# A change to a kernel

A Trainium2 kernel in Tile for eight cores. Each change is traced through the code before it is run; then its result is given, and at the end why.

## The inputs

From the reference program:

~~~python
kernel_name = 'mk_adaln_d1_jaxref_r4_254cea'
~~~

The reference program's inputs, by name, type and shape, before any split over the cores:

~~~text
L0_attn_x: bfloat16 [4, 2048, 256]
L0_attn_qkv_w: bfloat16 [256, 768]
L0_attn_qkv_b: bfloat16 [768]
L0_attn_out_w: bfloat16 [256, 256]
L0_attn_out_b: bfloat16 [256]
L0_ffn_gate_w: bfloat16 [16, 256]
L0_ffn_gate_bias: bfloat16 [16]
L0_ffn_w1: bfloat16 [16, 192, 256]
L0_ffn_w2: bfloat16 [16, 256, 192]
L0_ffn_w3: bfloat16 [16, 192, 256]
L0_ffn_ws1: bfloat16 [192, 256]
L0_ffn_ws2: bfloat16 [256, 192]
L0_ffn_ws3: bfloat16 [192, 256]
L0_c: bfloat16 [4, 256]
L0_wmod: bfloat16 [256, 1536]
~~~

## The kernel

This version passes the check below.

~~~python
import numpy as np
import ml_dtypes
from concourse import mybir
import concourse.bass as bass
BF = mybir.dt.bfloat16
F32 = mybir.dt.float32
I32 = mybir.dt.int32
ACT = mybir.ActivationFunctionType
OP = mybir.AluOpType
AX = mybir.AxisListType
B, T, D = 4, 2048, 256
H, HD = 16, 16
E, I = 16, 192
NCH = 4
MT = 26
FREE = 256
def input_shard_spec():
    ab = ("core_a", "core_b")
    return {"L0_attn_x": (ab, None, None), "L0_c": (ab, None)}
def _tables():
    bf = ml_dtypes.bfloat16
    inv = 1.0 / 10000.0 ** (np.arange(0, HD, 2, dtype=np.float32) / HD)
    fr = np.arange(T, dtype=np.float32)[:, None] * inv[None, :].astype(np.float32)
    rope = np.concatenate([np.sin(fr), np.cos(fr)], -1).astype(np.float32)
    S = rope[:, 0::2].T
    C = rope[:, 1::2].T
    C16 = np.concatenate([C, C], 0)
    S16 = np.concatenate([S, S], 0)
    tab = np.zeros((2, 128, 2, T), np.float32)
    mask = np.zeros((2, 128, 64), np.float32)
    for par in range(2):
        perm = np.concatenate(
            [np.concatenate([t * 128 + par * 64 + np.arange(64), t * 128 + (1 - par) * 64 + np.arange(64)]) for t in range(16)]
        )
        tab[par, :, 0] = np.tile(C16[:, perm], (8, 1))
        tab[par, :, 1] = np.tile(S16[:, perm], (8, 1))
        p = np.arange(64)
        mask[par, :64] = (p[:, None] <= p[None, :]).astype(np.float32)
        mask[par, 64:] = float(par)
    p = np.arange(128)
    cols = np.stack(
        [(p // 16) % 2 == 0, (p // 16) % 2 == 1, p % 32 == 16, p % 32 == 0], 1
    ).astype(np.float32)
    misc = np.zeros((128, 136), np.float32)
    misc[:, :128] = np.eye(128)
    misc[:, 128:136] = (p[:, None] // 16) == np.arange(8)[None, :]
    return tab.astype(bf), mask.astype(bf), cols, misc.astype(bf), np.eye(128, dtype=np.float32)
def kernel(tc, ins, outs):
    nc = tc.nc
    out = outs[0]
    x = ins["L0_attn_x"]
    tab, mask, cols, misc, ident32 = _tables()
    tab_d = nc.inline_tensor(tab, name="ropetab")
    mask_d = nc.inline_tensor(mask, name="masktab")
    cols_d = nc.inline_tensor(cols, name="colstab")
    misc_d = nc.inline_tensor(misc, name="misctab")
    id32_d = nc.inline_tensor(ident32, name="ident32tab")
    idx16 = np.zeros((128, 2, 16), np.int32)
    idx16[:] = 15 - np.arange(16)[None, None, :]
    idx4 = np.zeros((128, 8), np.int32)
    idx4[:] = 3 - (np.arange(8) % 4)[None, :]
    idx_d = nc.inline_tensor(np.concatenate([idx16.reshape(128, 32), idx4], 1), name="idxtab")
    comb_d = [nc.dram_tensor(f"comb_dram{c}", [E, 256], BF) for c in range(NCH)]
    from contextlib import ExitStack
    with ExitStack() as st:
        const = st.enter_context(tc.sbuf_pool(name="const", bufs=1))
        wk = st.enter_context(tc.sbuf_pool(name="wk", bufs=2))
        pp = st.enter_context(tc.sbuf_pool(name="pp", bufs=4))
        rp = st.enter_context(tc.sbuf_pool(name="rp", bufs=8))
        ps_s = st.enter_context(tc.psum_pool(name="ps_s", bufs=2))
        ps_a = st.enter_context(tc.psum_pool(name="ps_a", bufs=1))
        ps_y = st.enter_context(tc.psum_pool(name="ps_y", bufs=1))
        ps_g = st.enter_context(tc.psum_pool(name="ps_g", bufs=2))
        def gu(shape, dt, name):
            return ps_g.tile(shape, dt, name=name, tag="gu")
        pid = nc.sync.partition_id()
        par = nc.sync.snap(pid % 2)
        opar = nc.sync.snap(1 - par)
        def raw(shape, name):
            return rp.tile(shape, BF, name=name, tag="raw")
        xt = [raw([128, 4, D], f"xt{c}") for c in range(NCH)]
        xv = x[:, :, :].rearrange("b (t two i) d -> (b two) i t d", two=2, i=64)
        c_col = const.tile([128, 2], BF, name="c_col")
        nc.scalar.dma_start(out=c_col[:], in_=ins["L0_c"][0, :].rearrange("(k p) -> p k", p=128))
        wqkv = [raw([128, 768], f"wqkv{k}") for k in range(2)]
        wmod = const.tile([128, 2, 1536], BF, name="wmod")
        nc.sync.dma_start(out=xt[0][0:64], in_=xv[bass.ds(par, 1), :, 0:4, :])
        nc.sync.dma_start(out=xt[0][64:128], in_=xv[bass.ds(opar, 1), :, 0:4, :])
        nc.scalar.dma_start(out=wmod[:], in_=ins["L0_wmod"][:, :].rearrange("(k p) n -> p k n", p=128))
        for k in range(2):
            nc.scalar.dma_start(out=wqkv[k][:], in_=ins["L0_attn_qkv_w"][128 * k : 128 * k + 128, :])
        miscs = const.tile([128, 136], BF, name="miscs")
        nc.gpsimd.dma_start(out=miscs[:], in_=misc_d[:, :])
        identb = miscs[:, 0:128]
        colc = const.tile([128, 4], F32, name="colc")
        nc.gpsimd.dma_start(out=colc[:], in_=cols_d[:, :])
        brow = const.tile([1, 768], BF, name="brow")
        nc.gpsimd.dma_start(out=brow[:], in_=ins["L0_attn_qkv_b"][:].rearrange("(o n) -> o n", o=1))
        rtab = const.tile([128, 2, T], BF, name="rtab")
        tv = tab_d[:, :, :, :]
        nc.sync.dma_start(out=rtab[:, :, 0:512], in_=tv[bass.ds(par, 1), :, :, 0:512])
        for c in range(1, NCH):
            nc.sync.dma_start(out=xt[c][0:64], in_=xv[bass.ds(par, 1), :, 4 * c : 4 * c + 4, :])
            nc.sync.dma_start(out=xt[c][64:128], in_=xv[bass.ds(opar, 1), :, 4 * c : 4 * c + 4, :])
        maskt = const.tile([128, 64], BF, name="maskt")
        nc.sync.dma_start(out=maskt[:], in_=mask_d[:, :, :][bass.ds(par, 1), :, :])
        nc.sync.dma_start(out=rtab[:, :, 512:], in_=tv[bass.ds(par, 1), :, :, 512:])
        xo = const.tile([128, 8, D], BF, name="xo")
        xo_v = x[:, :, :].rearrange("b (cq tt two i) d -> (b two) tt i cq d", two=2, i=64, tt=2)
        for tt in range(2):
            nc.sync.dma_start(out=xo[64 * tt : 64 * tt + 64], in_=xo_v[bass.ds(par, 1), tt, :, :, :])
        wo_raw = const.tile([128, 2, D], BF, name="wo_raw")
        nc.gpsimd.dma_start(out=wo_raw[:], in_=ins["L0_attn_out_w"][:, :].rearrange("(k p) n -> p k n", p=128))
        obrow = const.tile([1, D], BF, name="obrow")
        nc.gpsimd.dma_start(out=obrow[:], in_=ins["L0_attn_out_b"][:].rearrange("(o n) -> o n", o=1))
        gw_raw = const.tile([16, D], BF, name="gw_raw")
        nc.gpsimd.dma_start(out=gw_raw[:], in_=ins["L0_ffn_gate_w"][:, :])
        gb16 = const.tile([128, E], BF, name="gb16")
        nc.gpsimd.dma_start(out=gb16[:], in_=ins["L0_ffn_gate_bias"][:].rearrange("(o n) -> o n", o=1).broadcast_to([128, E]))
        id32 = const.tile([128, 128], F32, name="id32")
        nc.gpsimd.dma_start(out=id32[:], in_=id32_d[:, :])
        idxt = const.tile([128, 40], I32, name="idxt")
        nc.gpsimd.dma_start(out=idxt[:], in_=idx_d[:, :])
        KE = const.tile([128, 2, T], BF, name="KE")
        KO = const.tile([128, 2, T], BF, name="KO")
        QE = const.tile([128, 2, 1024], BF, name="QE")
        QO = const.tile([128, 2, 1024], BF, name="QO")
        V = const.tile([128, 16, H, 17], BF, name="V")
        w1T = const.tile([128, 2, MT * 128], BF, name="w1T")
        w3T = const.tile([128, 2, MT * 128], BF, name="w3T")
        w2T = const.tile([128, MT, D], BF, name="w2T")
        nc.gpsimd.memset(V[:, :, :, 16:17], 1.0)
        ones1 = const.tile([1, 128], BF, name="ones1")
        nc.vector.memset(ones1[:], 1.0)
        mhalf = const.tile([128, 16], F32, name="mhalf")
        nc.gpsimd.memset(mhalf[:], -0.5)
        ctan = const.tile([128, 2], F32, name="ctan")
        nc.scalar.activation(ctan[:], c_col[:], ACT.Tanh, scale=0.5)
        csil = const.tile([128, 2], BF, name="csil")
        chalf = const.tile([128, 2], F32, name="chalf")
        nc.vector.tensor_scalar(out=chalf[:], in0=c_col[:], scalar1=0.5, scalar2=None, op0=OP.mult)
        nc.vector.scalar_tensor_tensor(out=csil[:], in0=ctan[:], scalar=1.0, in1=chalf[:], op0=OP.add, op1=OP.mult)
        csb = const.tile([128, 2, 128], BF, name="csb")
        nc.vector.tensor_copy(out=csb[:], in_=csil[:].unsqueeze(2).broadcast_to([128, 2, 128]))
        mps = gu([128, 12], F32, "mps")
        for j in range(12):
            for k in range(2):
                nc.tensor.matmul(mps[:, j : j + 1], lhsT=wmod[:, k, 128 * j : 128 * j + 128], rhs=csil[:, k : k + 1], start=(k == 0), stop=(k == 1))
        modc = const.tile([128, 12], F32, name="modc")
        nc.vector.tensor_copy(out=modc[:], in_=mps[:])
        opc = const.tile([128, 12], F32, name="opc")
        nc.vector.tensor_scalar(out=opc[:], in0=modc[:], scalar1=1.0, scalar2=None, op0=OP.add)
        sab = const.tile([128, 2], BF, name="sab")
        nc.vector.tensor_copy(out=sab[:], in_=modc[:, 0:2])
        Wp = [raw([128, 4, 256], f"Wp{k}") for k in range(2)]
        bp = const.tile([1, 4, 256], BF, name="bp")
        engs = [nc.vector, nc.scalar]
        def perm(dst, src, eng_i):
            s = src.rearrange("p (h j two) -> p h two j", h=H, two=2)
            da = dst[:, 0, :].rearrange("p (h two j) -> p h two j", h=H, two=2)
            db = dst[:, 1, :].rearrange("p (h two j) -> p h two j", h=H, two=2)
            if eng_i == 0:
                nc.vector.tensor_copy(out=da, in_=s)
                nc.vector.tensor_scalar(out=db[:, :, 0, :], in0=s[:, :, 1, :], scalar1=-1.0, scalar2=None, op0=OP.mult)
                nc.vector.tensor_copy(out=db[:, :, 1, :], in_=s[:, :, 0, :])
            else:
                nc.scalar.copy(da, s)
                nc.scalar.mul(db[:, :, 0, :], s[:, :, 1, :], -1.0)
                nc.scalar.copy(db[:, :, 1, :], s[:, :, 0, :])
        for k in range(2):
            for qk in range(2):
                perm(Wp[k][:, 2 * qk : 2 * qk + 2, :], wqkv[k][:, 256 * qk : 256 * qk + 256], k)
        for qk in range(2):
            perm(bp[:, 2 * qk : 2 * qk + 2, :], brow[:, 256 * qk : 256 * qk + 256], qk)
        bps = gu([128, 10], F32, "bps")
        for j in range(10):
            for k in range(2):
                lw = Wp[k][:, j // 2, 128 * (j % 2) : 128 * (j % 2) + 128] if j < 8 else wqkv[k][:, 512 + 128 * (j - 8) : 640 + 128 * (j - 8)]
                nc.tensor.matmul(bps[:, j : j + 1], lhsT=lw, rhs=sab[:, k : k + 1], start=(k == 0), stop=False)
            lb = bp[:, j // 2, 128 * (j % 2) : 128 * (j % 2) + 128] if j < 8 else brow[:, 512 + 128 * (j - 8) : 640 + 128 * (j - 8)]
            nc.tensor.matmul(bps[:, j : j + 1], lhsT=lb, rhs=ones1[:, 0:1], start=False, stop=True)
        bcol = const.tile([128, 10], F32, name="bcol")
        nc.vector.tensor_copy(out=bcol[:], in_=bps[:])
        bvb = const.tile([128, 2], BF, name="bvb")
        nc.vector.tensor_copy(out=bvb[:], in_=bcol[:, 8:10])
        Ws = const.tile([128, 2, 4, 256], BF, name="Ws")
        Wv = const.tile([128, 2, 256], BF, name="Wv")
        for k in range(2):
            nc.vector.tensor_scalar(out=Ws[:, k], in0=Wp[k][:], scalar1=opc[:, 2 + k : 3 + k], scalar2=None, op0=OP.mult)
            nc.vector.tensor_scalar(out=Wv[:, k], in0=wqkv[k][:, 512:768], scalar1=opc[:, 2 + k : 3 + k], scalar2=None, op0=OP.mult)
        eps5 = 1e-5
        def proj(c):
            xn = wk.tile([128, 4, D], BF, name="xn")
            mv = wk.tile([128, 4, 2], F32, name="mv")
            for t in range(4):
                s6 = wk.tile([128, 6], F32, name="s6")
                nc.vector.bn_stats(out=s6[:], in_=xt[c][:, t, :])
                nc.vector.bn_aggr(out=mv[:, t, :], in_=s6[:])
            ve = wk.tile([128, 4], F32, name="ve")
            nc.vector.tensor_scalar(out=ve[:], in0=mv[:, :, 1], scalar1=eps5, scalar2=None, op0=OP.add)
            rs = wk.tile([128, 4], F32, name="rs")
            nc.gpsimd.tensor_tensor(out=rs[:], in0=ve[:], in1=mhalf[:, 0:4], op=OP.pow)
            yield
            for t in range(4):
                nc.vector.tensor_scalar(out=xn[:, t, :], in0=xt[c][:, t, :], scalar1=mv[:, t, 0:1], scalar2=rs[:, t : t + 1], op0=OP.subtract, op1=OP.mult)
            yield
            tp = gu([128, 2, 4, 128], BF, "tp")
            for t in range(4):
                for k in range(2):
                    nc.tensor.transpose(tp[:, k, t, :], xn[:, t, 128 * k : 128 * k + 128], identb)
            cs = slice(512 * c, 512 * c + 512)
            xnT = wk.tile([128, 2, 4, 128], BF, name="xnT")
            nc.vector.tensor_copy(out=xnT[:], in_=tp[:])
            yield
            own = xnT
            rto = rtab[:, :, cs].rearrange("p s (t f) -> p s t f", t=4)
            for g in range(2):
                q1 = gu([128, 2, 4, 64], F32, "q1")
                for ab in range(2):
                    for k in range(2):
                        nc.tensor.matmul(q1[:, ab], lhsT=Ws[:, k, ab, 128 * g : 128 * g + 128], rhs=own[:, k, :, 0:64], start=(k == 0), stop=(k == 1))
                ta = wk.tile([128, 2, 256], BF, name="ta_q")
                for ab in range(2):
                    nc.vector.scalar_tensor_tensor(
                        out=ta[:, ab].rearrange("p (t f) -> p t f", t=4), in0=q1[:, ab], scalar=bcol[:, 2 * ab + g : 2 * ab + g + 1],
                        in1=rto[:, ab, :, 0:64], op0=OP.add, op1=OP.mult)
                qs = wk.tile([128, 256], BF, name="qs")
                nc.vector.tensor_tensor(out=qs[:], in0=ta[:, 0], in1=ta[:, 1], op=OP.add)
                nc.vector.tensor_scalar(out=QE[:, g, 256 * c : 256 * c + 256], in0=qs[:], scalar1=colc[:, 0:1], scalar2=None, op0=OP.mult)
                nc.vector.tensor_scalar(out=QO[:, g, 256 * c : 256 * c + 256], in0=qs[:], scalar1=colc[:, 1:2], scalar2=None, op0=OP.mult)
                yield
                ta = wk.tile([128, 2, 512], BF, name="ta_k")
                for ab in range(2):
                    k1 = gu([128, 512], F32, "k1")
                    for k in range(2):
                        nc.tensor.matmul(k1[:], lhsT=Ws[:, k, 2 + ab, 128 * g : 128 * g + 128], rhs=xnT[:, k].rearrange("p t f -> p (t f)"), start=(k == 0), stop=(k == 1))
                    nc.vector.scalar_tensor_tensor(
                        out=ta[:, ab], in0=k1[:], scalar=bcol[:, 4 + 2 * ab + g : 5 + 2 * ab + g], in1=rtab[:, ab, cs], op0=OP.add, op1=OP.mult)
                    yield
                ks = wk.tile([128, 512], BF, name="ks")
                nc.vector.tensor_tensor(out=ks[:], in0=ta[:, 0], in1=ta[:, 1], op=OP.add)
                nc.vector.tensor_scalar(out=KE[:, g, cs], in0=ks[:], scalar1=colc[:, 0:1], scalar2=colc[:, 2:3], op0=OP.mult, op1=OP.add)
                nc.vector.tensor_scalar(out=KO[:, g, cs], in0=ks[:], scalar1=colc[:, 1:2], scalar2=colc[:, 3:4], op0=OP.mult, op1=OP.add)
                yield
            for t2 in range(2):
                vp = gu([128, 2, 256], F32, "vp")
                for t in range(2):
                    tt = 4 * c + 2 * t2 + t
                    for k in range(2):
                        nc.tensor.matmul(vp[:, t], lhsT=xnT[:, k, 2 * t2 + t, :], rhs=Wv[:, k, :], start=(k == 0), stop=(k == 1))
                    nc.vector.tensor_copy(out=V[:, tt, :, 0:16], in_=vp[:, t].rearrange("p (h d) -> p h d", h=H))
                yield
        gab = const.tile([128, 2, D], F32, name="gab")
        Wo = const.tile([128, 2, D], BF, name="Wo")
        obg = const.tile([1, D], BF, name="obg")
        gwT = const.tile([128, 2, E], F32, name="gwT")
        def wprep_small():
            gp = gu([128, 2, D], F32, "gp")
            for j, off in ((0, 512), (1, 1280)):
                for k in range(2):
                    nc.tensor.matmul(gp[:, j], lhsT=csb[:, k, :], rhs=wmod[:, k, off : off + 256], start=(k == 0), stop=(k == 1))
            sg = wk.tile([128, 2, D], F32, name="sg", tag="yg")
            ag = wk.tile([128, 2, D], F32, name="ag", tag="yg")
            nc.vector.tensor_scalar(out=sg[:], in0=gp[:], scalar1=0.0, scalar2=2.0, op0=OP.is_ge, op1=OP.mult)
            nc.vector.tensor_scalar(out=sg[:], in0=sg[:], scalar1=-1.0, scalar2=None, op0=OP.add)
            nc.vector.tensor_tensor(out=ag[:], in0=sg[:], in1=gp[:], op=OP.mult)
            nc.vector.scalar_tensor_tensor(out=gab[:], in0=ag[:], scalar=0.25, in1=sg[:], op0=OP.max, op1=OP.mult)
            nc.vector.tensor_tensor(out=Wo[:], in0=wo_raw[:], in1=gab[:, 0:1, :].broadcast_to([128, 2, D]), op=OP.mult)
            yield
            op = gu([1, D], F32, "op")
            for k in range(2):
                nc.tensor.matmul(op[:], lhsT=bvb[:, k : k + 1], rhs=wo_raw[:, k, :], start=(k == 0), stop=False)
            nc.tensor.matmul(op[:], lhsT=ones1[:, 0:1], rhs=obrow[:], start=False, stop=True)
            nc.vector.tensor_tensor(out=obg[:], in0=op[:], in1=gab[0:1, 0, :], op=OP.mult)
            gt = gu([128, 2, E], BF, "gt")
            for k in range(2):
                nc.tensor.transpose(gt[:, k, :], gw_raw[:, 128 * k : 128 * k + 128], miscs[0:16, 0:16])
            nc.vector.tensor_copy(out=gwT[:], in_=gt[:])
            yield
        groups = [(0, 6), (6, 6), (12, 6), (18, 6), (24, 2)]
        def load_rows(w, ws, m0, n, name):
            r = raw([128, 6, D], name)
            if m0 < 24:
                nc.gpsimd.dma_start(out=r[:], in_=ins[w][:, :, :].flatten_outer_dims()[128 * m0 : 128 * (m0 + n), :].rearrange("(m p) h -> p m h", p=128))
            else:
                nc.gpsimd.memset(r[64:128, 1, :], 0.0)
                nc.gpsimd.dma_start(out=r[:, 0, :], in_=ins[ws][0:128, :])
                nc.gpsimd.dma_start(out=r[0:64, 1, :], in_=ins[ws][128:192, :])
            return r
        def load_cols(m0, n, name):
            r = raw([128, 2, 768], name)
            if m0 < 24:
                e0 = m0 * 128 // I
                for k in range(2):
                    nc.gpsimd.dma_start(
                        out=r[:, k, :].rearrange("p (e i) -> p e i", i=I),
                        in_=ins["L0_ffn_w2"][e0 : e0 + 4, 128 * k : 128 * k + 128, :].rearrange("e p i -> p e i"))
            else:
                nc.gpsimd.memset(r[:, :, I:256], 0.0)
                for k in range(2):
                    nc.gpsimd.dma_start(out=r[:, k, 0:I], in_=ins["L0_ffn_ws2"][128 * k : 128 * k + 128, :])
            return r
        def wprep():
            for m0, n in groups:
                r1 = load_rows("L0_ffn_w1", "L0_ffn_ws1", m0, n, "r1")
                r3 = load_rows("L0_ffn_w3", "L0_ffn_ws3", m0, n, "r3")
                r2 = load_cols(m0, n, "r2")
                for h in range(0, n, 3):
                    hn = min(3, n - h)
                    for dst, r in ((w1T, r1), (w3T, r3)):
                        tp = gu([128, 2, 3, 128], BF, "tp")
                        for i in range(hn):
                            for k in range(2):
                                nc.tensor.transpose(tp[:, k, i, :], r[:, h + i, 128 * k : 128 * k + 128], identb)
                        nc.vector.tensor_copy(out=dst[:, :, 128 * (m0 + h) : 128 * (m0 + h + hn)].rearrange("p k (i f) -> p k i f", i=hn), in_=tp[:, :, 0:hn, :])
                        yield
                    tp = gu([128, 3, 2, 128], BF, "tp")
                    for i in range(hn):
                        for k in range(2):
                            nc.tensor.transpose(tp[:, i, k, :], r2[:, k, 128 * (h + i) : 128 * (h + i) + 128], identb)
                    src = tp[:, 0:hn].rearrange("p i k f -> p i (k f)")
                    if m0 < 24:
                        nc.vector.tensor_copy(out=w2T[:, m0 + h : m0 + h + hn, :], in_=src)
                    else:
                        nc.vector.tensor_scalar(out=w2T[:, m0 + h : m0 + h + hn, :], in0=src, scalar1=0.5, scalar2=None, op0=OP.mult)
                    yield
        attn_t = {}
        def attn_units(c):
            units = []
            for g in range(2):
                for par_h, KX, QX in ((0, KE, QE), (1, KO, QO)):
                    for r0 in (0, 2):
                        hs = [(r0, 2 * r0 + par_h), (r0 + 1, 2 * (r0 + 1) + par_h)]
                        first = par_h == 0 and r0 == 0
                        last = par_h == 1 and r0 == 2
                        for kt in range(0, 4 * c, 2):
                            units.append((g, KX, QX, hs, "full", kt, first and kt == 0, False))
                        units.append((g, KX, QX, hs, "d02", 4 * c, first and c == 0, False))
                        units.append((g, KX, QX, hs, "d13", 4 * c, False, last))
            return units
        def emit_S(c, u):
            g, KX, QX, hs, kind, kt, _, _ = u
            s = ps_s.tile([128, 2, 512], F32, name="st", tag="st")
            q0 = 256 * c
            if kind == "full":
                segs = [(kt, 0, 0, 256), (kt + 1, 256, 0, 256)]
            elif kind == "d02":
                segs = [(kt, 0, 0, 256), (kt + 2, 256, 128, 128)]
            else:
                segs = [(kt + 1, 0, 64, 192), (kt + 3, 192, 192, 64)]
            for k, o, q, n in segs:
                for i, (r, _) in enumerate(hs):
                    nc.tensor.matmul(
                        s[:, i, o : o + n], lhsT=KX[32 * r : 32 * r + 32, g, 128 * k : 128 * k + 128],
                        rhs=QX[32 * r : 32 * r + 32, g, q0 + q : q0 + q + n], start=True, stop=True, skip_group_check=True)
            return s
        def emit_exp(c, u, s):
            kind = u[4]
            if kind == "full":
                p = pp.tile([128, 2, 512], BF, name="pt", tag="pt")
                nc.scalar.activation(p[:], s[:], ACT.Exp, scale=0.25)
            elif kind == "d02":
                p = pp.tile([128, 2, 512], BF, name="pt", tag="pt")
                nc.scalar.activation(p[:, :, 0:384], s[:, :, 0:384], ACT.Exp, scale=0.25)
                m = p[:, :, 0:384].rearrange("p h (a b) -> p h a b", a=3)[:, :, 0:3:2, 0:64]
                nc.vector.tensor_tensor(out=m, in0=m, in1=maskt[:].unsqueeze(1).unsqueeze(1).broadcast_to([128, 2, 2, 64]), op=OP.mult)
            else:
                p = pp.tile([128, 2, 512], BF, name="pt", tag="pt")
                nc.scalar.activation(p[:, :, 0:256], s[:, :, 0:256], ACT.Exp, scale=0.25)
                m = p[:, :, 0:256].rearrange("p h (a b) -> p h a b", a=4)[:, :, 0:4:3, :]
                nc.vector.tensor_tensor(out=m, in0=m, in1=maskt[:].unsqueeze(1).unsqueeze(1).broadcast_to([128, 2, 2, 64]), op=OP.mult)
            return p
        acc_t = {}
        def emit_AV(c, u, p):
            g, KX, QX, hs, kind, kt, first, last = u
            if first:
                acc_t[0] = ps_a.tile([128, 2, 8, 17], F32, name="acc", tag="acc")
            acc = acc_t[0]
            if kind == "full":
                ops = [(kt + j, qb, 0, 256 * j + 128 * qb) for j in range(2) for qb in range(2)]
            elif kind == "d02":
                ops = [(kt, 0, 0, 0), (kt, 1, 0, 128), (kt + 2, 1, 0, 256)]
            else:
                ops = [(kt + 1, 0, 64, 0), (kt + 1, 1, 0, 64), (kt + 3, 1, 64, 192)]
            nops = len(ops) * 2
            n = 0
            for i, (_, hh) in enumerate(hs):
                for t, qb, p0, o in ops:
                    nc.tensor.matmul(
                        acc[p0:128, qb, hh, :], lhsT=p[:, i, o : o + 128 - p0], rhs=V[:, t, 8 * g + hh, :],
                        start=(first and n == 0), stop=(last and n == nops - 1), skip_group_check=True)
                    n += 1
            if last:
                if g == 0:
                    attn_t[c] = wk.tile([128, 2, D], BF, name="attn")
                rec = wk.tile([128, 2, 8], F32, name="rec")
                nc.vector.reciprocal(out=rec[:], in_=acc[:, :, :, 16])
                nc.vector.tensor_tensor(
                    out=attn_t[c][:, :, 128 * g : 128 * g + 128].rearrange("p q (h d) -> p q h d", h=8), in0=acc[:, :, :, 0:16],
                    in1=rec[:].unsqueeze(3).broadcast_to([128, 2, 8, 16]), op=OP.mult)
        x1_t, h2T_t, cb_t = {}, {}, {}
        mt = lambda name, shape=[128, 32], dt=F32: wk.tile(shape, dt, name=name)
        def post(c):
            at = attn_t[c]
            aT = wk.tile([128, 2, 2, 128], BF, name="aT")
            tp = gu([128, 2, 2, 128], BF, "tp")
            for k in range(2):
                for qb in range(2):
                    nc.tensor.transpose(tp[:, k, qb, :], at[:, qb, 128 * k : 128 * k + 128], identb)
            nc.vector.tensor_copy(out=aT[:], in_=tp[:])
            yield
            pj = gu([128, 2, D], F32, "pj")
            for qb in range(2):
                for k in range(2):
                    nc.tensor.matmul(pj[:, qb], lhsT=aT[:, k, qb, :], rhs=Wo[:, k, :], start=(k == 0), stop=False)
                nc.tensor.matmul(pj[:, qb], lhsT=ones1[:], rhs=obg[:], start=False, stop=True)
            x1 = wk.tile([128, 2, D], F32, name="x1", bufs=3)
            x1_t[c] = x1
            nc.vector.tensor_tensor(out=x1[:], in0=pj[:], in1=xo[:, 2 * c : 2 * c + 2, :], op=OP.add)
            mv = mt("mv2", [128, 2, 2])
            for qb in range(2):
                s6 = mt("s62", [128, 6])
                nc.vector.bn_stats(out=s6[:], in_=x1[:, qb, :])
                nc.vector.bn_aggr(out=mv[:, qb, :], in_=s6[:])
            ve = mt("ve2", [128, 2])
            nc.vector.tensor_scalar(out=ve[:], in0=mv[:, :, 1], scalar1=eps5, scalar2=None, op0=OP.add)
            rs = mt("rs2", [128, 2])
            nc.gpsimd.tensor_tensor(out=rs[:], in0=ve[:], in1=mhalf[:, 0:2], op=OP.pow)
            yield
            h2 = wk.tile([128, 2, D], F32, name="h2", bufs=1)
            for qb in range(2):
                nc.vector.tensor_scalar(out=h2[:, qb, :], in0=x1[:, qb, :], scalar1=mv[:, qb, 0:1], scalar2=rs[:, qb : qb + 1], op0=OP.subtract, op1=OP.mult)
            yield
            tf = gu([128, 2, 2, 128], F32, "tf")
            for k in range(2):
                for qb in range(2):
                    nc.tensor.transpose(tf[:, k, qb, :], h2[:, qb, 128 * k : 128 * k + 128], id32[:])
            h2f = wk.tile([128, 2, 256], F32, name="h2f", bufs=1)
            h2T = wk.tile([128, 2, 256], BF, name="h2T", bufs=3)
            h2T_t[c] = h2T
            for k in range(2):
                nc.vector.tensor_scalar(
                    out=h2f[:, k, :], in0=tf[:, k].rearrange("p a b -> p (a b)"), scalar1=opc[:, 8 + k : 9 + k], scalar2=modc[:, 6 + k : 7 + k], op0=OP.mult, op1=OP.add)
            nc.vector.tensor_copy(out=h2T[:], in_=h2f[:])
            yield
            lg = gu([128, 2, E], F32, "lg")
            for qb in range(2):
                for k in range(2):
                    nc.tensor.matmul(lg[:, qb], lhsT=h2f[:, k, 128 * qb : 128 * qb + 128], rhs=gwT[:, k, :], start=(k == 0), stop=(k == 1))
            th = mt("th", [128, 2, E])
            nc.scalar.activation(th[:], lg[:], ACT.Tanh, scale=0.5)
            yield
            v = nc.vector
            sc = mt("sc", [128, 2, E])
            v.tensor_scalar(out=sc[:], in0=th[:], scalar1=0.5, scalar2=0.5, op0=OP.mult, op1=OP.add)
            sb = mt("sb", [128, 8, 4])
            v.tensor_tensor(out=sb[:].rearrange("p (q a) b -> p q (a b)", q=2), in0=sc[:], in1=gb16[:].unsqueeze(1).broadcast_to([128, 2, E]), op=OP.add)
            def keyed(src, n, bits, code, name):
                k1 = mt(name + "k1", [128, n], I32)
                v.tensor_scalar(out=k1[:], in0=src.bitcast(I32), scalar1=31, scalar2=bits, op0=OP.arith_shift_right, op1=OP.bitwise_and)
                v.tensor_tensor(out=k1[:], in0=k1[:], in1=code, op=OP.bitwise_xor)
                k2 = mt(name + "k2", [128, n], I32)
                v.tensor_scalar(out=k2[:], in0=src.bitcast(I32), scalar1=-1 - bits, scalar2=None, op0=OP.bitwise_and)
                k3 = mt(name + "k3", [128, n], I32)
                v.tensor_tensor(out=k3[:], in0=k2[:], in1=k1[:], op=OP.bitwise_or)
                return k3[:].bitcast(F32)
            sbp = sb[:].rearrange("p g (a b) -> p g a b", b=2)
            mx = mt("mx", [128, 8, 2])
            sm = mt("sm", [128, 8, 2])
            v.tensor_tensor(out=mx[:], in0=sbp[:, :, :, 0], in1=sbp[:, :, :, 1], op=OP.max)
            v.tensor_tensor(out=sm[:], in0=sbp[:, :, :, 0], in1=sbp[:, :, :, 1], op=OP.add)
            t1 = mt("t1", [128, 8])
            t2 = mt("t2", [128, 8])
            gs = mt("gs", [128, 8])
            v.tensor_tensor(out=t1[:], in0=mx[:, :, 0], in1=mx[:, :, 1], op=OP.add)
            v.tensor_tensor(out=t2[:], in0=sm[:, :, 0], in1=sm[:, :, 1], op=OP.max)
            v.tensor_tensor(out=gs[:], in0=t1[:], in1=t2[:], op=OP.max)
            gk = keyed(gs[:], 8, 3, idxt[:, 32:40], "g").rearrange("p (q a b) -> p q a b", q=2, a=2)
            gmx = mt("gmx", [128, 2, 2])
            gmn = mt("gmn", [128, 2, 2])
            v.tensor_tensor(out=gmx[:], in0=gk[:, :, :, 0], in1=gk[:, :, :, 1], op=OP.max)
            v.tensor_tensor(out=gmn[:], in0=gk[:, :, :, 0], in1=gk[:, :, :, 1], op=OP.min)
            u1 = mt("u1", [128, 2])
            u2 = mt("u2", [128, 2])
            v.tensor_tensor(out=u1[:], in0=gmx[:, :, 0], in1=gmx[:, :, 1], op=OP.min)
            v.tensor_tensor(out=u2[:], in0=gmn[:, :, 0], in1=gmn[:, :, 1], op=OP.max)
            sec = mt("sec", [128, 2])
            v.tensor_tensor(out=sec[:], in0=u1[:], in1=u2[:], op=OP.max)
            em = mt("em", [128, 8])
            v.tensor_tensor(out=em[:].rearrange("p (q a) -> p q a", q=2), in0=gk.rearrange("p q a b -> p q (a b)"), in1=sec[:].unsqueeze(2).broadcast_to([128, 2, 4]), op=OP.is_ge)
            pen = mt("pen", [128, 8])
            v.tensor_scalar(out=pen[:], in0=em[:], scalar1=-1.0, scalar2=1e30, op0=OP.add, op1=OP.mult)
            yield
            ek = keyed(sb[:].rearrange("p g e -> p (g e)"), 32, 15, idxt[:, 0:32], "e").rearrange("p (g e) -> p g e", e=4)
            mm = mt("mm", [128, 8, 4])
            v.tensor_tensor(out=mm[:], in0=ek, in1=em[:].unsqueeze(2).broadcast_to([128, 8, 4]), op=OP.mult)
            v.tensor_tensor(out=mm[:], in0=mm[:], in1=pen[:].unsqueeze(2).broadcast_to([128, 8, 4]), op=OP.add)
            m8 = mt("m8", [128, 2, 8])
            mmq = mm[:].rearrange("p (q a) e -> p q (a e)", q=2)
            for qb in range(2):
                v.max(out=m8[:, qb, :], in_=mmq[:, qb, :])
            sl = mt("sl", [128, 2, E])
            v.tensor_tensor(out=sl[:], in0=mmq, in1=m8[:, :, 3:4].broadcast_to([128, 2, E]), op=OP.is_ge)
            v.tensor_tensor(out=sl[:], in0=sl[:], in1=sc[:], op=OP.mult)
            ws = mt("wsum", [128, 2])
            v.tensor_reduce(out=ws[:], in_=sl[:], axis=AX.X, op=OP.add)
            v.tensor_scalar(out=ws[:], in0=ws[:], scalar1=1e-20, scalar2=None, op0=OP.add)
            wr = mt("wr", [128, 2])
            v.reciprocal(out=wr[:], in_=ws[:])
            cm = wk.tile([128, 2, E], BF, name="cm")
            for qb in range(2):
                v.tensor_scalar(out=cm[:, qb, :], in0=sl[:, qb, :], scalar1=wr[:, qb : qb + 1], scalar2=1.25, op0=OP.mult, op1=OP.mult)
            yield
            ct = gu([16, 2, 128], BF, "ct")
            for qb in range(2):
                nc.tensor.transpose(ct[:, qb, :], cm[:, qb, :], identb)
            cT = wk.tile([16, 256], BF, name="cT")
            nc.vector.tensor_copy(out=cT[:].rearrange("p (q f) -> p q f", q=2), in_=ct[:])
            nc.sync.dma_start(out=comb_d[c][:, :], in_=cT[:])
            cv = comb_d[c][:, :].rearrange("(j two) (o f) -> two o j f", two=2, o=1)
            cb_t[c] = []
            for j0 in range(0, 8, 2):
                cb = raw([128, 6, 256], "cb")
                cb_t[c].append(cb)
                cbv = cb[:].rearrange("p (j m) f -> p m j f", m=3)
                js = slice(j0, j0 + 2)
                nc.sync.dma_start(out=cbv[:, 0], in_=cv[0][:, js].broadcast_to([128, 2, 256]))
                nc.sync.dma_start(out=cbv[0:64, 1], in_=cv[0][:, js].broadcast_to([64, 2, 256]))
                nc.sync.dma_start(out=cbv[64:128, 1], in_=cv[1][:, js].broadcast_to([64, 2, 256]))
                nc.sync.dma_start(out=cbv[:, 2], in_=cv[1][:, js].broadcast_to([128, 2, 256]))
            yield
        order = [24, 25] + list(range(24))
        def moe(c):
            h2T = h2T_t[c]
            y = ps_y.tile([128, 2, D], F32, name="y", tag="y")
            for n, m in enumerate(order):
                b = gu([128, 2, 256], F32, "gub")
                for j, w in ((0, w1T), (1, w3T)):
                    for k in range(2):
                        nc.tensor.matmul(b[:, j], lhsT=w[:, k, 128 * m : 128 * m + 128], rhs=h2T[:, k, :], start=(k == 0), stop=(k == 1))
                t = wk.tile([128, 256], F32, name="tm", bufs=3)
                nc.scalar.activation(t[:], b[:, 0], ACT.Tanh, scale=0.5)
                a = wk.tile([128, 256], BF, name="am", bufs=3)
                nc.vector.scalar_tensor_tensor(out=a[:], in0=t[:], scalar=1.0, in1=b[:, 0], op0=OP.add, op1=OP.mult)
                hh = wk.tile([128, 256], BF, name="hm", bufs=3)
                nc.vector.tensor_tensor(out=hh[:], in0=a[:], in1=b[:, 1], op=OP.mult)
                if m < 24:
                    h3 = wk.tile([128, 256], BF, name="hc", bufs=3)
                    nc.vector.tensor_tensor(out=h3[:], in0=hh[:], in1=cb_t[c][m // 6][:, m % 6, :], op=OP.mult)
                else:
                    h3 = hh
                for qb in range(2):
                    nc.tensor.matmul(y[:, qb], lhsT=h3[:, 128 * qb : 128 * qb + 128], rhs=w2T[:, m, :],
                                     start=(n == 0 and qb == 0), stop=(n == MT - 1 and qb == 1), skip_group_check=True)
                yield
            yg = wk.tile([128, 2, D], F32, name="yg")
            nc.vector.tensor_tensor(out=yg[:], in0=y[:], in1=gab[:, 1:2, :].broadcast_to([128, 2, D]), op=OP.mult)
            mine = wk.tile([128, 2, D], BF, name="mine", bufs=2)
            nc.vector.tensor_tensor(out=mine[:], in0=yg[:], in1=x1_t[c][:], op=OP.add)
            every = wk.tile([128, 8, 2, D], BF, name="every", bufs=1)
            with tc.collective(replica_groups=[list(range(8))], shared_outs=[every[:]], sems=1) as cc:
                inc = cc.remote_dma_broadcast_einops(every[:], mine[:], remote_sem=cc.sems[0], repeat="R p q f -> S p R q f")
                cc.wait_inc(cc.sems[0], inc, acquire=[every[:]])
            for r in range(8):
                ov = out[r // 2].rearrange("(cq tt two i) d -> two tt i cq d", two=2, i=64, tt=2)
                for tt in range(2):
                    nc.sync.dma_start(out=ov[r % 2, tt, :, 2 * c : 2 * c + 2, :], in_=every[64 * tt : 64 * tt + 64, r, :, :])
            yield
        def drain(gens):
            for g in gens:
                for _ in g:
                    pass
        def chain(gens):
            for g in gens:
                yield from g
        def attention(c, bgs, nbg):
            units = attn_units(c)
            n = len(units)
            bg = chain(bgs)
            done = 0.0
            S = {0: emit_S(c, units[0])}
            P = {}
            for i in range(n):
                if i + 1 < n:
                    S[i + 1] = emit_S(c, units[i + 1])
                P[i] = emit_exp(c, units[i], S.pop(i))
                if i >= 1:
                    emit_AV(c, units[i - 1], P.pop(i - 1))
                while done < (i + 1) * nbg / n:
                    next(bg, None)
                    done += 1
            emit_AV(c, units[n - 1], P.pop(n - 1))
            for _ in bg:
                pass
        drain([proj(0)])
        attention(0, [proj(1)], 14)
        attention(1, [proj(2), wprep_small(), wprep(), post(0)], 14 + 2 + 21 + 8)
        attention(2, [proj(3), post(1), moe(0)], 14 + 8 + 27)
        attention(3, [post(2), moe(1), moe(2)], 8 + 54)
        drain([post(3), moe(3)])
~~~

## The check

Each version is built for the chip and then run in the instruction-level simulator with its race detector on. The run must end, and the outputs must be finite and agree with the reference within bounds. A version can fail by a data race, a semaphore race, a deadlock, NaN or inf, wrong values, a read of memory that it has not written, or a refusal by the build. The simulator fills memory that was never written with NaN and refuses most reads of bytes that still belong to an earlier tile. Tile gives a tile its slot at its first write; tiles of one tag take their slots in the order in which the code first writes them, while other ready work may be reordered; a deadlock over slots is found when the kernel is built.

## Change 1, to the kernel above

~~~diff
--- before.py
+++ after.py
@@ -27,6 +27,7 @@
     C16 = np.concatenate([C, C], 0)
     S16 = np.concatenate([S, S], 0)
     tab = np.zeros((2, 128, 2, T), np.float32)
+    big = 3.0e38
     mask = np.zeros((2, 128, 64), np.float32)
     for par in range(2):
         perm = np.concatenate(
@@ -35,8 +36,8 @@
         tab[par, :, 0] = np.tile(C16[:, perm], (8, 1))
         tab[par, :, 1] = np.tile(S16[:, perm], (8, 1))
         p = np.arange(64)
-        mask[par, :64] = (p[:, None] <= p[None, :]).astype(np.float32)
-        mask[par, 64:] = float(par)
+        mask[par, :64] = big * (p[:, None] <= p[None, :])
+        mask[par, 64:] = big * par
     p = np.arange(128)
     cols = np.stack(
         [(p // 16) % 2 == 0, (p // 16) % 2 == 1, p % 32 == 16, p % 32 == 0], 1
@@ -363,12 +364,12 @@
                 p = pp.tile([128, 2, 512], BF, name="pt", tag="pt")
                 nc.scalar.activation(p[:, :, 0:384], s[:, :, 0:384], ACT.Exp, scale=0.25)
                 m = p[:, :, 0:384].rearrange("p h (a b) -> p h a b", a=3)[:, :, 0:3:2, 0:64]
-                nc.vector.tensor_tensor(out=m, in0=m, in1=maskt[:].unsqueeze(1).unsqueeze(1).broadcast_to([128, 2, 2, 64]), op=OP.mult)
+                nc.vector.tensor_tensor(out=m, in0=m, in1=maskt[:].unsqueeze(1).unsqueeze(1).broadcast_to([128, 2, 2, 64]), op=OP.min)
             else:
                 p = pp.tile([128, 2, 512], BF, name="pt", tag="pt")
                 nc.scalar.activation(p[:, :, 0:256], s[:, :, 0:256], ACT.Exp, scale=0.25)
                 m = p[:, :, 0:256].rearrange("p h (a b) -> p h a b", a=4)[:, :, 0:4:3, :]
-                nc.vector.tensor_tensor(out=m, in0=m, in1=maskt[:].unsqueeze(1).unsqueeze(1).broadcast_to([128, 2, 2, 64]), op=OP.mult)
+                nc.vector.tensor_tensor(out=m, in0=m, in1=maskt[:].unsqueeze(1).unsqueeze(1).broadcast_to([128, 2, 2, 64]), op=OP.min)
             return p
         acc_t = {}
         def emit_AV(c, u, p):
@@ -532,26 +533,35 @@
         order = [24, 25] + list(range(24))
         def moe(c):
             h2T = h2T_t[c]
-            y = ps_y.tile([128, 2, D], F32, name="y", tag="y")
-            for n, m in enumerate(order):
-                b = gu([128, 2, 256], F32, "gub")
-                for j, w in ((0, w1T), (1, w3T)):
-                    for k in range(2):
-                        nc.tensor.matmul(b[:, j], lhsT=w[:, k, 128 * m : 128 * m + 128], rhs=h2T[:, k, :], start=(k == 0), stop=(k == 1))
-                t = wk.tile([128, 256], F32, name="tm", bufs=3)
-                nc.scalar.activation(t[:], b[:, 0], ACT.Tanh, scale=0.5)
-                a = wk.tile([128, 256], BF, name="am", bufs=3)
-                nc.vector.scalar_tensor_tensor(out=a[:], in0=t[:], scalar=1.0, in1=b[:, 0], op0=OP.add, op1=OP.mult)
-                hh = wk.tile([128, 256], BF, name="hm", bufs=3)
-                nc.vector.tensor_tensor(out=hh[:], in0=a[:], in1=b[:, 1], op=OP.mult)
-                if m < 24:
-                    h3 = wk.tile([128, 256], BF, name="hc", bufs=3)
-                    nc.vector.tensor_tensor(out=h3[:], in0=hh[:], in1=cb_t[c][m // 6][:, m % 6, :], op=OP.mult)
-                else:
-                    h3 = hh
-                for qb in range(2):
-                    nc.tensor.matmul(y[:, qb], lhsT=h3[:, 128 * qb : 128 * qb + 128], rhs=w2T[:, m, :],
-                                     start=(n == 0 and qb == 0), stop=(n == MT - 1 and qb == 1), skip_group_check=True)
+            y = None
+            B, H3 = {}, {}
+            for n in range(MT + 2):
+                if n < MT:
+                    m = order[n]
+                    b = gu([128, 2, 256], F32, "gub")
+                    for j, w in ((0, w1T), (1, w3T)):
+                        for k in range(2):
+                            nc.tensor.matmul(b[:, j], lhsT=w[:, k, 128 * m : 128 * m + 128], rhs=h2T[:, k, :], start=(k == 0), stop=(k == 1))
+                    t = wk.tile([128, 256], F32, name="tm", bufs=3)
+                    nc.scalar.activation(t[:], b[:, 0], ACT.Tanh, scale=0.5)
+                    a = wk.tile([128, 256], BF, name="am", bufs=2)
+                    nc.vector.scalar_tensor_tensor(out=a[:], in0=t[:], scalar=1.0, in1=b[:, 0], op0=OP.add, op1=OP.mult)
+                    h3 = wk.tile([128, 256], BF, name="hc", bufs=4)
+                    if m < 24:
+                        hh = wk.tile([128, 256], BF, name="hm", bufs=3)
+                        nc.vector.tensor_tensor(out=hh[:], in0=a[:], in1=b[:, 1], op=OP.mult)
+                        nc.gpsimd.tensor_tensor(out=h3[:], in0=hh[:], in1=cb_t[c][m // 6][:, m % 6, :], op=OP.mult)
+                    else:
+                        nc.vector.tensor_tensor(out=h3[:], in0=a[:], in1=b[:, 1], op=OP.mult)
+                    H3[n] = h3
+                if n >= 2:
+                    m = order[n - 2]
+                    if y is None:
+                        y = ps_y.tile([128, 2, D], F32, name="y", tag="y")
+                    h3 = H3.pop(n - 2)
+                    for qb in range(2):
+                        nc.tensor.matmul(y[:, qb], lhsT=h3[:, 128 * qb : 128 * qb + 128], rhs=w2T[:, m, :],
+                                         start=(n == 2 and qb == 0), stop=(n == MT + 1 and qb == 1), skip_group_check=True)
                 yield
             yg = wk.tile([128, 2, D], F32, name="yg")
             nc.vector.tensor_tensor(out=yg[:], in0=y[:], in1=gab[:, 1:2, :].broadcast_to([128, 2, D]), op=OP.mult)
@@ -573,28 +583,52 @@
         def chain(gens):
             for g in gens:
                 yield from g
-        def attention(c, bgs, nbg):
-            units = attn_units(c)
-            n = len(units)
-            bg = chain(bgs)
-            done = 0.0
-            S = {0: emit_S(c, units[0])}
+        class Stream:
+            def __init__(self, gens, start, end, steps):
+                self.g, self.start, self.end, self.steps, self.done = chain(gens), start, end, steps, 0
+            def run(self, i):
+                if i < self.start:
+                    return
+                want = self.steps if i + 1 >= self.end else self.steps * (i + 1 - self.start) / (self.end - self.start)
+                while self.done < want:
+                    self.done += 1
+                    next(self.g, None)
+                if i + 1 >= self.end:
+                    for _ in self.g:
+                        pass
+        drain([proj(0)])
+        units = []
+        base = []
+        for c in range(NCH):
+            base.append(len(units))
+            units += [(c,) + u for u in attn_units(c)]
+        n = len(units)
+        nu = [16, 32, 48, 64]
+        NP, NM = 14, MT + 3
+        streams = [
+            Stream([proj(1)], 0, base[1] - 2, NP),
+            Stream([proj(2), wprep_small(), wprep()], base[1], base[2] - 2, NP + 2 + 21),
+            Stream([post(0)], base[1] + 4, base[2] - 2, 8),
+            Stream([proj(3)], base[2], base[2] + 24, NP),
+            Stream([post(1)], base[2] + 4, base[2] + 20, 8),
+            Stream([moe(0)], base[2] + 8, base[3], NM),
+            Stream([post(2)], base[3] + 4, base[3] + 24, 8),
+            Stream([moe(1), moe(2)], base[3], n, 2 * NM),
+        ]
+        with tc.manual_schedule(engines={mybir.EngineType.PE}):
+            S = {0: emit_S(0, units[0][1:])}
             P = {}
             for i in range(n):
+                c, u = units[i][0], units[i][1:]
+                P[i] = emit_exp(c, u, S.pop(i))
+                late = i >= 1 and units[i - 1][7]
+                if i >= 1 and not late:
+                    emit_AV(units[i - 1][0], units[i - 1][1:], P.pop(i - 1))
                 if i + 1 < n:
-                    S[i + 1] = emit_S(c, units[i + 1])
-                P[i] = emit_exp(c, units[i], S.pop(i))
-                if i >= 1:
-                    emit_AV(c, units[i - 1], P.pop(i - 1))
-                while done < (i + 1) * nbg / n:
-                    next(bg, None)
-                    done += 1
-            emit_AV(c, units[n - 1], P.pop(n - 1))
-            for _ in bg:
-                pass
-        drain([proj(0)])
-        attention(0, [proj(1)], 14)
-        attention(1, [proj(2), wprep_small(), wprep(), post(0)], 14 + 2 + 21 + 8)
-        attention(2, [proj(3), post(1), moe(0)], 14 + 8 + 27)
-        attention(3, [post(2), moe(1), moe(2)], 8 + 54)
+                    S[i + 1] = emit_S(units[i + 1][0], units[i + 1][1:])
+                for st_ in streams:
+                    st_.run(i)
+                if late:
+                    emit_AV(units[i - 1][0], units[i - 1][1:], P.pop(i - 1))
+            emit_AV(units[n - 1][0], units[n - 1][1:], P.pop(n - 1))
         drain([post(3), moe(3)])
~~~

### Trace

**Step 1. The diff, hunk by hunk.**
- `_tables`: adds `big = 3.0e38`. The mask table holds 0 or big instead of 0 or 1, still as bf16 [2,128,64].
- `emit_exp`: both `OP.mult` become `OP.min` on `pt` tiles with `maskt`.
- `moe`: a two-trip lag between the gate/up matmuls and the `y` matmuls. `y` is created late, tag `am` goes to 2 buffers and `hc` to 4, the `cb` product moves to `nc.gpsimd`, and m ≥ 24 writes `hc` directly. `B` is unused. Yields go from 27 to 29.
- Driver: one flat loop over all units. `Stream` objects run background generators in windows, PE is under `tc.manual_schedule`, and one AV per accumulator is issued late.

**Step 2. Mask values.**
Is 3.0e38 finite in bf16? The largest finite bf16 is about 3.39e38, so it rounds to a finite value. `min(p, 0)` with p = exp(...) ≥ 0 is 0, and `min(p, big)` is p for finite p. The table still goes through `mask.astype(bf)`. Equivalent to the product.

**Step 3. moe.**
Trips n = 0 and 1 make `H3[0]`, `H3[1]`. At n = 2, `m = order[0]` = 24, `y` is created and start is true for qb = 0. At n = 27, `m = order[25]` = 23 and stop is true for qb = 1. At most three `hc` tiles are pending against four buffers.

The new GpSimd operands are `h3`, `hh` and `cb`, all SBUF. The Trainium skill bars GpSimd from PSUM, and none of these is there. The PSUM operand `b[:, 1]` stays on VectorE, one PSUM input per instruction. Legal.

**Step 4. The unit list and the late flag.**
`attn_units(c)` gives 8·(2c+2) units: 16, 32, 48, 64. So `base` = [0, 16, 48, 96] and n = 160.

A flat unit is `(c, g, KX, QX, hs, kind, kt, first, last)`, so `units[i - 1][7]` is `first`. Is that the wrong index? A late unit is then the one that opens an accumulator; its AV is issued at the end of trip i, while AV i comes in trip i+1. Accumulation order is kept, and `P.pop(i - 1)` finds its key in both branches.

**Step 5. Projection windows.**
`proj(1)` has end = 14 and is drained at i = 13. The first S of c = 1 is issued at i = 15, so KE, QE and V for chunk 1 are written earlier in the code. `proj(2)`'s stream ends with i = 45, while S of unit 48 is issued at i = 47. `proj(3)` ends with i = 71, well ahead of i = 95. These three hold.

**Step 6. post(0) against attn_t[0].**
Start is base[1] + 4 = 20. The last unit of c = 0 is number 15, whose AV is issued at i = 16 and writes the second half of `attn_t[0]`. That precedes trip 20.

**Step 7. post(0) against wprep_small.**
Formerly `attention(1, [proj(2), wprep_small(), wprep(), post(0)], ...)` chained `post(0)` behind the weight preparation. Now two streams share trips 20 to 45. Does `post(0)` still meet `Wo` and `obg` after their writes?

`Wo` is written only by `nc.vector.tensor_tensor(out=Wo[:], in0=wo_raw[:], ...)` inside `wprep_small`, before its first yield. `obg` is written only after that yield.

`proj` yields 3 times, then 4 per g (q, two in the `ab` loop, `ks`), then 2 for V: 3 + 8 + 2 = 13. So chain step 14 first enters `wprep_small`.

The stream has start 16, end 46, steps 14 + 2 + 21 = 37. Its want at trip i is 37·(i−15)/30:
- i = 16: 1.23, so 2 steps done.
- i = 23: 37·8/30 = 9.87, so 10 steps done, still inside `proj(2)`.
- i = 25: 12.33, so 13 steps.
- i = 26: 13.57, so 14 steps: `Wo` and `gab` written.
- i = 27: 14.8, so 15 steps: `obg` and `gwT` written.

`post(0)` has start 20, end 46, steps 8. Its want is 8·(i−19)/26:
- i = 20: 0.31, so step 1: the transposes and `aT`.
- i = 22: 0.92, nothing.
- i = 23: 1.23, so step 2.

Step 2 runs the code after the first yield: `nc.tensor.matmul(pj[:, qb], lhsT=aT[:, k, qb, :], rhs=Wo[:, k, :], ...)`, then `lhsT=ones1[:], rhs=obg[:]`. These are traced at trip 23, three trips ahead of the instruction that first writes `Wo` and four ahead of the one for `obg`.

**Step 8. Can anything restore the order?**
Could dependency tracking put the write first? The tracked dependencies follow the traced order: a read traced before a write gives at most a write-after-read edge, which holds the write behind the read. The PE stream is moreover under `tc.manual_schedule`.

Could another line fill these tiles earlier? `Wo = const.tile(...)` and `obg = const.tile(...)` only create them; `const` has one buffer and each tile its own name. A tile gets its slot at its first write, so at the read `Wo` has neither slot nor bytes. The suspicion stands: a read of memory never written, on every schedule.

**Step 9. The other readers of that preparation.**
`gwT` is read in `post(0)` step 5, which needs 8·(i−19)/26 > 4, so i = 33, after trip 27. That is in order. `gab`, `w1T`, `w3T` and `w2T` are read by `moe(0)` from base[2] + 8 = 56, after the drain at i = 45.

**Step 10. Later streams.**
`post(1)` runs over 52 to 67, with `moe(1)` from 96. `post(2)` runs over 100 to 119. `moe(2)` follows 29 steps of `moe(1)` at 58/64 per trip, near trip 127, when `h2T_t[2]` and `cb_t[2]` exist. On `raw`, the `cb` tiles of `post(0)` come at step 8, i = 42, among the last `r` tiles: four `cb` plus `xt[3]` leave three of eight slots for a group's `r1`, `r3`, `r2`. No separate fault is established there.

**Step 11. Weighing.**
The mask, the lagged `moe` and the unit indexing hold. The certain fault is `post(0)` step 2 at trip 23 reading `Wo` (and `obg`) ahead of the writes at trips 26 and 27. It does not depend on timing. The build may object to the unslotted read, or the simulator may meet it as unwritten bytes; either way its kind is a read of memory never written. NaN on the way would be only its consequence. The forecast is a failure of kind G.

Verdict before the run: it reads memory that it has not written, or goes out of bounds (chance of passing: 3 in 100).

### Result

The version read memory that it had not written, or went out of bounds.

~~~text
concourse.bass_interp.WorkerFailure: Worker process crashed during simulation: 1 (exit code 1), 2 (exit code 1), 3 (exit code 1), 4 (exit code 1), 5 (exit code 1), 6 (exit code 1), 7 (exit code 1), 8 (exit code 1)
Worker 1 raised RuntimeError: Attempt to read data for sbuf tensor Wo_281 (id: 51) accessed memory that's uninitialized
(The other workers' errors are in this exception's `raised`, and on stderr.)
~~~

## Trying a fix

Step 7 found it: the message's `Wo_281` is `Wo`, read by `post(0)` step 2 at trip 23, before `wprep_small` writes it at 26. `obg` has the same slip. Both writes must be traced first; putting `wprep_small()` at its chain's head supplies both and keeps the windows.

~~~diff
--- before.py
+++ after.py
@@ -608,5 +608,5 @@
         streams = [
             Stream([proj(1)], 0, base[1] - 2, NP),
-            Stream([proj(2), wprep_small(), wprep()], base[1], base[2] - 2, NP + 2 + 21),
+            Stream([wprep_small(), proj(2), wprep()], base[1], base[2] - 2, NP + 2 + 21),
             Stream([post(0)], base[1] + 4, base[2] - 2, 8),
             Stream([proj(3)], base[2], base[2] + 24, NP),
~~~

Trip 16 now takes two steps of the chain, both in `wprep_small`, so `Wo`, `gab`, `obg` and `gwT` are written before `post(0)` starts at trip 20. `proj(2)` ends at step 15, near trip 27, before trip 47. Slots of `raw` stay exactly full at worst: four `cb`, `xt[3]` and three of a group. A slot deadlock or an order fault in the collectives, hidden so far, is the remaining risk. Chance of passing: 84 in 100.

The patched version passed the check.

The pass confirms that the moved writes cure the fault and that the new order shows no other fault the check can see; the patched version was not run on a chip. All separate streams and windows stay. What is given up is small: `proj(2)` comes two chain steps later in the code. Starting `post(0)` at `base[1] + 12`, trip 28, would also put its reads after the writes, by giving up some of its overlap. Hunks that no run tested alone are not proven singly.

## Why change 1 failed

A tile must be written in traced order before anything that needs its data reads it. The simulator refuses most reads of unwritten bytes, this one among them, as the message shows; the traced order itself comes from the code. Before the change one chain kept it: `post(0)` was its last member, behind the whole preparation. A chip would be harmed too (not run): the matmuls would use whatever bytes the tile held, spoiling `x1` and the output of chunk 0.

The trace in hindsight. The forecast was right. Steps 7 and 8 decided it, and both hold. The result settles step 11's doubt whether "The build may object to the unslotted read": the build went through and the simulator met the bytes as uninitialized. It also shows that of the two tiles read in the second step of `post(0)` the first, `Wo`, is the one reported. Steps 2, 3 and 4, and the later streams of step 10, cover parts that stand unchanged in the patched version, which passes.

To carry over. When generators that ran in one chain are split into separately paced streams, list what each step reads from another stream and compute the trip of both the first write and the first read from the pacing formula.
